# A change to a kernel

A Trainium2 kernel in Tile for eight cores. Each change is traced through the code before it is run; then its result is given, and at the end why.

## The inputs

From the reference program:

~~~python
kernel_name = 'mk_perceiver_d1_seqx_r2_09b28c'
~~~

The reference program's inputs, by name, type and shape, before any split over the cores:

~~~text
x: bfloat16 [8, 128, 512]
ctx_1024: bfloat16 [8, 2048, 512]
L0_xattn_Wq: bfloat16 [512, 512]
L0_xattn_Wk: bfloat16 [512, 512]
L0_xattn_Wv: bfloat16 [512, 512]
L0_xattn_Wo: bfloat16 [512, 512]
L0_xattn_bo: bfloat16 [512]
L0_attn_wq: bfloat16 [512, 1024]
L0_attn_wk_down: bfloat16 [512, 64]
L0_attn_wv_down: bfloat16 [512, 64]
L0_attn_wk_up: bfloat16 [32, 128]
L0_attn_wv_up: bfloat16 [32, 128]
L0_attn_wo: bfloat16 [1024, 512]
L0_ffn_Wg: bfloat16 [512, 8]
L0_ffn_Wu: bfloat16 [8, 512, 1024]
L0_ffn_Wd: bfloat16 [8, 1024, 512]
L0_ffn_W1: bfloat16 [512, 1024]
L0_ffn_W2: bfloat16 [1024, 512]
~~~

## The kernel

This version passes the check below.

~~~python
from concourse import mybir
import concourse.bass as bass
from concourse import masks
from concourse.libnrt import PhysicalAddress
from concourse.replica_groups import get_dma_mask_from_physical, logical_to_physical_core_id
AF = mybir.ActivationFunctionType
ALU = mybir.AluOpType
AX = mybir.AxisListType
BF = mybir.dt.bfloat16
F32 = mybir.dt.float32
RANK = ("core_a", "core_b", "hbm")
def input_shard_spec():
    return {"x": (RANK, None, None), "ctx_1024": (RANK, None, None)}
def kernel(tc, ins, outs):
    nc = tc.nc
    out = outs[0]
    from contextlib import ExitStack
    with ExitStack() as es:
        cst = es.enter_context(tc.tile_pool(name="cst", bufs=1))
        wts = es.enter_context(tc.tile_pool(name="wts", bufs=1))
        wk = es.enter_context(tc.tile_pool(name="wk", bufs=2))
        pp = es.enter_context(tc.psum_pool(name="pp", bufs=1))
        class Banks:
            def __init__(self, ids):
                self.ids, self.i = ids, 0
            def tile(self, shape, dt, name=None):
                b = self.ids[self.i % len(self.ids)]
                self.i += 1
                return pp.tile(shape, dt, name=f"bank{b}")
        pm, ps = Banks([0, 1]), Banks([2, 3, 4, 5])
        x_bf = cst.tile([128, 512], BF, name="x_bf")
        def wload(name, key, k, n, eng=nc.sync, src=None):
            t = wts.tile([128, k, n], BF, name=name)
            s = ins[key][:, :] if src is None else src
            eng.dma_start(out=t[:], in_=s.rearrange("(k p) n -> p k n", p=128))
            return t
        exp_ = es.enter_context(tc.tile_pool(name="exp_", bufs=10))
        big = tc.tile_pool(name="big", bufs=1)
        bigp = big.__enter__()
        ctx = ins["ctx_1024"]
        ctxT = [None] * 4
        def load_ctx(c, parts=1):
            ctxT[c] = bigp.tile([128, 4, 512], BF, name="ctxT", bufs=4)
            w = 512 // parts
            for i in range(parts):
                nc.sync.dma_start_transpose(out=ctxT[c][:, :, i * w:(i + 1) * w],
                                            in_=ctx[0, c * 512 + i * w:c * 512 + (i + 1) * w, :])
        def wbig(name, key, eng, parts=1):
            t = bigp.tile([128, 4, 512], BF, name=name)
            w = 512 // parts
            for i in range(parts):
                eng.dma_start(out=t[:, :, i * w:(i + 1) * w],
                              in_=ins[key][:, i * w:(i + 1) * w].rearrange("(k p) n -> p k n", p=128))
            return t
        wk_t = wbig("wk_t", "L0_xattn_Wk", nc.scalar, 2)
        load_ctx(0, 2)
        nc.sync.dma_start(out=x_bf[:], in_=ins["x"].rearrange("o n d -> (o n) d"))
        wv_t = wbig("wv_t", "L0_xattn_Wv", nc.sync)
        wq_t = wbig("wq_t", "L0_xattn_Wq", nc.sync)
        for c in range(1, 4):
            load_ctx(c)
        seq = [("L0_ffn_W1", None, 4), ("L0_ffn_W2", None, 8)]
        for e in range(8):
            seq += [("L0_ffn_Wu", e, 4), ("L0_ffn_Wd", e, 8)]
        ffw = []
        def load_ffn(pool, tag, cnt):
            for _ in range(cnt):
                key, e, k = seq[len(ffw)]
                t = pool.tile([128, k, 4096 // k], BF, name=tag)
                src = ins[key][:, :] if e is None else ins[key][e]
                nc.sync.dma_start(out=t[:], in_=src.rearrange("(k p) n -> p k n", p=128))
                ffw.append(t)
        wo_t = wload("wo_t", "L0_xattn_Wo", 4, 512)
        bo_t = cst.tile([128, 512], BF, name="bo_t")
        nc.gpsimd.memset(bo_t[:], 0.0)
        sel0 = cst.tile([128, 128], BF, name="sel0")
        nc.gpsimd.memset(sel0[:], 0.0)
        nc.gpsimd.memset(sel0[0:1, :], 1.0)
        nc.sync.dma_start(out=bo_t[0:1, :], in_=ins["L0_xattn_bo"].rearrange("(o d) -> o d", o=1))
        awq_t = wload("awq_t", "L0_attn_wq", 4, 1024)
        dn_t = wts.tile([128, 4, 128], BF, name="dn_t")
        nc.sync.dma_start(out=dn_t[:, :, 0:64], in_=ins["L0_attn_wk_down"].rearrange("(k p) n -> p k n", p=128))
        nc.sync.dma_start(out=dn_t[:, :, 64:128], in_=ins["L0_attn_wv_down"].rearrange("(k p) n -> p k n", p=128))
        kup = wts.tile([128, 2, 128], BF, name="kup")
        vup = wts.tile([128, 2, 128], BF, name="vup")
        nc.gpsimd.memset(kup[:], 0.0)
        nc.gpsimd.memset(vup[:], 0.0)
        for g in range(2):
            nc.sync.dma_start(out=kup[g * 32:(g + 1) * 32, g, :], in_=ins["L0_attn_wk_up"][:, :])
            nc.sync.dma_start(out=vup[64 + g * 32:64 + (g + 1) * 32, g, :], in_=ins["L0_attn_wv_up"][:, :])
        awo_t = wload("awo_t", "L0_attn_wo", 8, 512)
        wg_t = wload("wg_t", "L0_ffn_Wg", 4, 8)
        load_ffn(exp_, "fw", 10)
        ident = cst.tile([128, 128], BF, name="ident")
        masks.make_identity(nc, ident[:])
        cmask = cst.tile([128, 4, 128], BF, name="cmask")
        nc.gpsimd.memset(cmask[:], 0.0)
        nc.gpsimd.affine_select(out=cmask[:], in_=cmask[:], pattern=[[0, 4], [1, 128]],
                                compare_op=ALU.is_ge, fill=-1e30, base=0, channel_multiplier=-1)
        nc.scalar.preload_act_table_set("natural_log_exp_and_others")
        zw = cst.tile([128, 512], BF, name="zw")
        nc.vector.memset(zw[:], 0.0)
        eps = cst.tile([128, 1], F32, name="eps")
        nc.vector.memset(eps[:], 1e-5)
        ones = cst.tile([128, 128], BF, name="ones")
        nc.vector.memset(ones[:], 1.0)
        iota = cst.tile([128, 256], F32, name="iota")
        nc.gpsimd.iota(iota[:], pattern=[[1, 256]], base=0, channel_multiplier=0,
                       allow_small_or_imprecise_dtypes=True)
        tri = cst.tile([128, 128], BF, name="tri")
        nc.gpsimd.memset(tri[:], 1.0)
        nc.gpsimd.affine_select(out=tri[:], in_=tri[:], pattern=[[1, 128]],
                                compare_op=ALU.is_gt, fill=0.0, base=0, channel_multiplier=-1)
        wz = pm.tile([128, 512], F32, name="mm")
        def warm(dst, rhs, n=1):
            for _ in range(n):
                nc.tensor.matmul(dst, zw[:, 0:128], rhs, start=True, stop=True, skip_group_check=True)
        warm(wz[:], zw[:], 8)
        def stats(srcs):
            st = wk.tile([128, 2, 6], F32, name="ln_st")
            for i, sr_ in enumerate(srcs):
                nc.vector.bn_stats(st[:, i, :], sr_)
            mv = wk.tile([128, 2], F32, name="ln_mv")
            nc.vector.bn_aggr(mv[:], st[:, 0:len(srcs), :].rearrange("p a b -> p (a b)"))
            lv = wk.tile([128, 1], F32, name="ln_lv")
            nc.scalar.activation(lv[:], mv[:, 1:2], AF.Ln, bias=eps[:])
            rs = wk.tile([128, 1], F32, name="ln_rs")
            nc.scalar.activation(rs[:], lv[:], AF.Exp, scale=-0.5)
            return mv, rs
        def norm_t(srcs, name):
            mv, rs = stats(srcs)
            xc = cst.tile([128, 512], BF, name=name + "c")
            nmean = wk.tile([128, 1], F32, name="nmean")
            nc.vector.tensor_scalar_mul(nmean[:], mv[:, 0:1], -1.0)
            nc.vector.tensor_scalar(out=xc[:, 0:256], in0=srcs[0], scalar1=mv[:, 0:1], scalar2=None, op0=ALU.subtract)
            nc.scalar.activation(xc[:, 256:512], srcs[1], AF.Identity, bias=nmean[:])
            dg = wk.tile([128, 128], BF, name="dg")
            nc.vector.tensor_scalar(out=dg[:], in0=ident[:], scalar1=rs[:], scalar2=None, op0=ALU.mult)
            o = cst.tile([128, 4, 128], BF, name=name + "T")
            for i in range(2):
                t = pm.tile([128, 2, 128], F32, name="mm")
                for j in range(2):
                    k = i * 2 + j
                    nc.tensor.matmul(t[:, j, :], xc[:, k * 128:(k + 1) * 128], dg[:], start=True, stop=True)
                if i == 0:
                    nc.scalar.copy(o[:, 0:2, :], t[:])
                else:
                    nc.vector.tensor_copy(o[:, 2:4, :], t[:])
            return xc, rs, o
        qT = cst.tile([128, 4, 128], BF, name="qT")
        mv0, rs0 = stats([x_bf[:]])
        xln = cst.tile([128, 512], BF, name="xln")
        nc.vector.tensor_scalar(out=xln[:], in0=x_bf[:], scalar1=mv0[:, 0:1], scalar2=rs0[:],
                                op0=ALU.subtract, op1=ALU.mult)
        xlnT = cst.tile([128, 4, 128], BF, name="xlnT")
        def xtrans():
            t = pm.tile([128, 4, 128], BF, name="mm")
            for k in range(4):
                nc.tensor.transpose(t[:, k, :], xln[:, k * 128:(k + 1) * 128], ident[:])
            nc.scalar.copy(xlnT[:], t[:])
        def qproj():
            for i in range(2):
                qp = ps.tile([128, 2, 128], F32, name="sp")
                for jj in range(2):
                    j = i * 2 + jj
                    for k in range(4):
                        nc.tensor.matmul(qp[:, jj, :], wq_t[:, k, j * 128:(j + 1) * 128], xlnT[:, k, :],
                                         start=(k == 0), stop=(k == 3))
                if i == 0:
                    nc.vector.tensor_copy(qT[:, 0:2, :], qp[:])
                else:
                    nc.scalar.copy(qT[:, 2:4, :], qp[:])
        oacc = [pp.tile([128, 4, 65], F32, name=f"bank{6 + i}") for i in range(2)]
        KTs, vas, pts = {}, {}, {}
        def kproj(c, js, parts=1):
            if c not in KTs:
                KTs[c] = bigp.tile([128, 4, 512], BF, name="KT", bufs=2)
            w = 512 // parts
            kps = [(pm if c else ps).tile([128, 512], F32, name="mm") for j in js]
            for i in range(parts):
                for j, kp in zip(js, kps):
                    for k in range(4):
                        nc.tensor.matmul(kp[:, i * w:(i + 1) * w], wk_t[:, k, j * 128:(j + 1) * 128],
                                         ctxT[c][:, k, i * w:(i + 1) * w], start=(k == 0), stop=(k == 3))
            for j, kp in zip(js, kps):
                if c == 0 and j in (1, 2):
                    nc.scalar.copy(KTs[c][:, j, :], kp[:])
                else:
                    nc.vector.tensor_copy(KTs[c][:, j, :], kp[:])
        def vproj(m):
            c, u = divmod(m, 4)
            if u == 0:
                vas[c] = bigp.tile([128, 4, 8, 65], BF, name="va", bufs=2)
                nc.gpsimd.memset(vas[c][:, :, :, 64:65], 1.0)
            vp = pm.tile([128, 8, 64], F32, name="mm")
            for k in range(4):
                nc.tensor.matmul(vp[:], ctxT[c][:, k, u * 128:(u + 1) * 128], wv_t[:, k, :],
                                 start=(k == 0), stop=(k == 3))
            if m in (0, 4):
                nc.scalar.copy(vas[c][:, u, :, 0:64], vp[:])
            else:
                nc.vector.tensor_copy(vas[c][:, u, :, 0:64], vp[:])
        def scores(ms):
            for m in ms:
                pts[m] = wk.tile([128, 2, 4, 128], BF, name="pt", bufs=4)
            sps = {m: [ps.tile([128, 4, 128], F32, name="sp") for _ in range(2)] for m in ms}
            for m in ms:
                c, u = divmod(m, 4)
                for j in range(4):
                    for par in range(2):
                        r = slice(par * 64, par * 64 + 64)
                        nc.tensor.matmul(sps[m][par][:, j, :], KTs[c][r, j, u * 128:(u + 1) * 128], qT[r, j, :],
                                         start=True, stop=True)
            for m in ms:
                for par in range(2):
                    nc.scalar.activation(pts[m][:, par], sps[m][par][:], AF.Exp, scale=0.125)
        def pv(m):
            c, u = divmod(m, 4)
            for h in range(8):
                nc.tensor.matmul(oacc[h // 4][:, h % 4, :], pts[m][:, h % 2, h // 2, :], vas[c][:, u, h, :],
                                 start=(m == 0 and h % 4 == 0), stop=(m == 15), skip_group_check=True)
        ET = mybir.EngineType
        region = tc.manual_schedule(engines={ET.PE})
        region.__enter__()
        kproj(0, [0, 1], 2)
        kproj(0, [2])
        kproj(0, [3])
        xtrans()
        vproj(0)
        vproj(1)
        qproj()
        vproj(2)
        vproj(3)
        K, V = (lambda c, j: lambda: kproj(c, [j])), (lambda m: lambda: vproj(m))
        work = [[K(1, 0), K(1, 1)], [K(1, 2), K(1, 3), V(4)],
                [V(5), K(2, 0), K(2, 1)], [V(6), K(2, 2), K(2, 3), V(7)],
                [V(8), K(3, 0), K(3, 1), V(9)], [V(10), K(3, 2), K(3, 3), V(11)],
                [V(12), V(13), V(14)], [V(15)]]
        for p in range(8):
            scores([2 * p, 2 * p + 1])
            for i, item in enumerate(work[p]):
                item()
                left = len(work[p]) - 1 - i
                if 0 < p < 7 and left < 2:
                    pv(2 * p - 1 - left)
            if p == 7:
                pv(12)
                pv(13)
        res = []
        for i in range(2):
            res.append(pp.tile([128, 256], F32, name=f"bank{i}"))
            nc.tensor.matmul(res[i][:], ident[:], x_bf[:, i * 256:i * 256 + 256], start=True, stop=False,
                             skip_group_check=True)
            nc.tensor.matmul(res[i][:], sel0[:], bo_t[:, i * 256:i * 256 + 256], start=False, stop=False,
                             skip_group_check=True)
            if i == 0:
                pv(14)
                pv(15)
        pm, ps = Banks([2, 3]), Banks([4, 5, 6, 7])
        big.__exit__(None, None, None)
        late_cm = tc.tile_pool(name="late", bufs=5, reuse_waits="tile")
        late = late_cm.__enter__()
        pidt = cst.tile([1, 1], mybir.dt.int32, name="pidt")
        nc.gpsimd.tensor_copy(pidt[:], iota[0:1, bass.ds(nc.gpsimd.partition_id(), 1)])
        load_ffn(late, "fl", 5)
        region.__exit__(None, None, None)
        region = tc.manual_schedule(engines={ET.PE, ET.DVE, ET.Activation})
        region.__enter__()
        rs = wk.tile([128, 8, 1], F32, name="rs")
        on = cst.tile([128, 8, 64], BF, name="on")
        for i in range(2):
            nc.vector.reciprocal(rs[:, i * 4:i * 4 + 4, :], oacc[i][:, :, 64:65])
        for j in range(4):
            hs, src = slice(2 * j, 2 * j + 2), oacc[j // 2][:, j % 2 * 2:j % 2 * 2 + 2, :]
            nc.vector.tensor_tensor(out=on[:, hs, :], in0=src[:, :, 0:64],
                                    in1=rs[:, hs, :].broadcast_to([128, 2, 64]), op=ALU.mult)
        H = [slice(0, 256), slice(256, 512)]
        onf = on[:].rearrange("p h d -> p (h d)")
        wz = pm.tile([128, 512], F32, name="mm")
        warm(wz[:], zw[:], 1)
        oT = cst.tile([128, 4, 128], BF, name="oT")
        for k in range(4):
            t = ps.tile([128, 128], BF, name="sp")
            nc.tensor.transpose(t[:], onf[:, k * 128:(k + 1) * 128], ident[:])
            (nc.scalar.copy if k < 2 else nc.vector.tensor_copy)(oT[:, k, :], t[:])
        for k in range(4):
            for i in range(2):
                nc.tensor.matmul(res[i][:], oT[:, k, :], wo_t[:, k, H[i]], start=False, stop=(k == 3),
                                 skip_group_check=True)
        wz = pm.tile([128, 512], F32, name="mm")
        warm(wz[:], oT[:].rearrange("p a b -> p (a b)"), 5)
        spm = []
        for g in range(2):
            sp = ps.tile([128, 4, 128], F32, name="sp")
            nc.tensor.matmul(sp[:], ident[:], cmask[:], start=True, stop=False, skip_group_check=True)
            spm.append(sp)
        _, _, x1T = norm_t([r[:] for r in res], "x1")
        lat = pm.tile([128, 128], F32, name="mm")
        for k in range(4):
            nc.tensor.matmul(lat[:], dn_t[:, k, :], x1T[:, k, :], start=(k == 0), stop=(k == 3))
        latT = cst.tile([128, 128], BF, name="latT")
        nc.vector.tensor_copy(latT[:], lat[:])
        q2 = cst.tile([128, 8, 128], BF, name="q2")
        kvs = cst.tile([128, 4, 128], BF, name="kvs")
        def q2mm(dst, h):
            for k in range(4):
                nc.tensor.matmul(dst, awq_t[:, k, h * 128:(h + 1) * 128], x1T[:, k, :], start=(k == 0), stop=(k == 3))
        p2s = []
        def scores2(g):
            for i in range(g + 1):
                w = 4 // (g + 1)
                ws = slice(i * w, i * w + w)
                nc.tensor.matmul(spm[g][:, ws, :], kvs[:, g, :], q2[:, g * 4 + i * w:g * 4 + i * w + w, :],
                                 start=False, stop=True, skip_group_check=True)
            p2 = wk.tile([128, 4, 128], BF, name="p2")
            nc.scalar.activation(p2[:], spm[g][:], AF.Exp, scale=float(128 ** -0.5))
            p2s.append(p2)
        qq = [ps.tile([128, 4, 128], F32, name="sp") for _ in range(2)]
        for h in range(4):
            q2mm(qq[0][:, h, :], h)
        nc.scalar.copy(q2[:, 0:4, :], qq[0][:])
        kk = pm.tile([128, 2, 128], F32, name="mm")
        for g2 in range(2):
            nc.tensor.matmul(kk[:, g2, :], kup[:, g2, :], latT[:], start=True, stop=True)
        nc.vector.tensor_copy(kvs[:, 0:2, :], kk[:])
        vv = pm.tile([128, 2, 128], F32, name="mm")
        nc.tensor.matmul(vv[:], latT[:], vup[:], start=True, stop=True)
        nc.vector.tensor_copy(kvs[:, 2:4, :], vv[:])
        qb = pm.tile([128, 2, 128], F32, name="mm")
        for h in range(4, 6):
            q2mm(qq[1][:, h - 4, :], h)
        nc.scalar.copy(q2[:, 4:6, :], qq[1][:, 0:2, :])
        for h in range(6, 8):
            q2mm(qb[:, h - 6, :], h)
        nc.vector.tensor_copy(q2[:, 6:8, :], qb[:])
        scores2(0)
        wz = pm.tile([128, 512], F32, name="mm")
        warm(wz[:], q2[:, 0:4, :], 1)
        scores2(1)
        yn = cst.tile([128, 8, 128], BF, name="yn")
        yT = cst.tile([128, 8, 128], BF, name="yT")
        r2 = cst.tile([128, 8, 1], F32, name="r2")
        def pv2(g):
            p2 = p2s[g]
            hs = slice(g * 4, g * 4 + 4)
            sm = pm.tile([128, 4, 1], F32, name="mm")
            for hh in range(4):
                nc.tensor.matmul(sm[:, hh, :], p2[:, hh, :], ones[:, 0:1], start=True, stop=True)
            nc.vector.reciprocal(r2[:, hs, :], sm[:])
            yps2 = []
            for i in range(2):
                yp = ps.tile([128, 2, 128], F32, name="sp")
                h0 = g * 4 + i * 2
                for j in range(2):
                    nc.tensor.matmul(yp[:, j, :], p2[:, i * 2 + j, :], kvs[:, 2 + g, :], start=True, stop=True)
                yps2.append(yp)
                for h in range(h0, h0 + 2) if i == 0 else ():
                    nc.vector.tensor_tensor(out=yn[:, h:h + 1, :], in0=yp[:, h - h0:h - h0 + 1, :],
                                            in1=r2[:, h:h + 1, :].broadcast_to([128, 1, 128]), op=ALU.mult)
            return yps2[1]
        def yscale(g, yp):
            for j in range(2):
                h = g * 4 + 2 + j
                nc.scalar.activation(yn[:, h, :], yp[:, j, :], AF.Copy, scale=r2[:, h, :])
        def ytrans(h, n, eng, banks=None):
            t = (banks or pm).tile([128, n, 128], BF, name="mm")
            for j in range(n):
                nc.tensor.transpose(t[:, j, :], yn[:, h + j, :], ident[:])
            eng(yT[:, h:h + n, :], t[:])
        def awo(k, i):
            nc.tensor.matmul(res[i][:], yT[:, k, :], awo_t[:, k, H[i]], start=False, stop=(k == 7),
                             skip_group_check=True)
        ps.i += 2
        yscale(0, pv2(0))
        wz = pm.tile([128, 512], F32, name="mm")
        warm(wz[:], p2s[0][:], 1)
        y1 = pv2(1)
        ytrans(0, 1, nc.scalar.copy)
        ytrans(1, 1, nc.scalar.copy)
        yscale(1, y1)
        ytrans(2, 2, nc.vector.tensor_copy, ps)
        for k in range(2):
            awo(k, 0), awo(k, 1)
        ytrans(4, 2, nc.scalar.copy)
        ytrans(6, 2, nc.vector.tensor_copy)
        for k in range(2, 6):
            awo(k, 0), awo(k, 1)
        for i in range(2):
            for k in range(6, 8):
                awo(k, i)
        wz = pm.tile([128, 512], F32, name="mm")
        warm(wz[:], yT[:, 4:8, :], 6)
        x2c, rs2, x2T = norm_t([r[:] for r in res], "x2")
        gl = wk.tile([128, 1], F32, name="gl")
        nc.scalar.activation(gl[:], x2T[:, 0, 0:1], AF.Gelu)
        x2n = cst.tile([128, 512], BF, name="x2n")
        nc.gpsimd.tensor_scalar(out=x2n[:], in0=x2c[:], scalar1=rs2[:], scalar2=None, op0=ALU.mult)
        def router(xT):
            lg = pm.tile([128, 8], F32, name="mm")
            for k in range(4):
                nc.tensor.matmul(lg[:], xT[:, k, :], wg_t[:, k, :], start=(k == 0), stop=(k == 3))
            return lg
        def top2(lg):
            mx = wk.tile([128, 8], F32, name="mx")
            nc.vector.max(out=mx[:], in_=lg[:])
            mi = wk.tile([128, 8], mybir.dt.uint32, name="mi")
            nc.vector.max_index(out=mi[:], in_max=mx[:], in_values=lg[:])
            mif = wk.tile([128, 2], F32, name="mif")
            nc.vector.tensor_copy(mif[:], mi[:, 0:2])
            return mx, mif
        def gate(mx):
            df = wk.tile([128, 1], F32, name="df")
            nc.vector.tensor_tensor(out=df[:], in0=mx[:, 0:1], in1=mx[:, 1:2], op=ALU.subtract)
            nc.scalar.activation(df[:], df[:], AF.Tanh, scale=0.5)
            cw = wk.tile([128, 2], F32, name="cw")
            nc.vector.tensor_scalar(out=cw[:, 0:1], in0=df[:], scalar1=0.5, scalar2=0.5, op0=ALU.mult, op1=ALU.add)
            nc.vector.tensor_scalar(out=cw[:, 1:2], in0=df[:], scalar1=-0.5, scalar2=0.5, op0=ALU.mult, op1=ALU.add)
            return cw
        lg = router(x2T)
        hTs, srs, xes = {}, {}, {}
        def up(e, f, rhs, hps):
            i, ff = divmod(f, 4)
            if ff == 0:
                hps.append(ps.tile([128, 4, 128], F32, name="sp"))
            u_t = ffw[2 * e + 2]
            o_ = hps[i][:, ff, :]
            for k in range(4):
                r_ = rhs[:, k, 0:128]
                if e >= 0:
                    nc.tensor.matmul(o_.shape_from_register(srs[e]), u_t[:, k, f * 128:(f + 1) * 128],
                                     r_.shape_from_register(srs[e]), start=(k == 0), stop=(k == 3))
                else:
                    nc.tensor.matmul(o_, u_t[:, k, f * 128:(f + 1) * 128], r_, start=(k == 0), stop=(k == 3))
            if ff == 3:
                if i == 0:
                    hTs[e] = wk.tile([128, 8, 128], BF, name="hT", bufs=4)
                ho = hTs[e][:, i * 4:(i + 1) * 4, :]
                if e >= 0:
                    sa = nc.scalar.shape_register(0)
                    nc.scalar.activation(ho.shape_from_register(sa), hps[i][:].shape_from_register(sa), AF.Gelu)
                else:
                    nc.scalar.activation(ho, hps[i][:], AF.Gelu)
        hps = []
        for f in range(5):
            up(-1, f, x2T, hps)
        mx, mif = top2(lg)
        mk1 = wk.tile([128, 8], BF, name="mk1")
        nc.vector.tensor_scalar(out=mk1[:], in0=iota[:, 0:8], scalar1=mif[:, 0:1], scalar2=None, op0=ALU.is_equal)
        mk = wk.tile([128, 8], BF, name="mk")
        nc.vector.scalar_tensor_tensor(out=mk[:], in0=iota[:, 0:8], scalar=mif[:, 1:2], in1=mk1[:],
                                       op0=ALU.is_equal, op1=ALU.add)
        dt_ = pm.tile([128, 8], F32, name="mm")
        nc.tensor.matmul(dt_[:], tri[:], mk[:], start=True, stop=False, skip_group_check=True)
        for e in range(7):
            nc.tensor.matmul(dt_[:, e + 1:8], ones[:], mk[:, e:e + 1].broadcast_to([128, 7 - e]),
                             start=False, stop=(e == 6), skip_group_check=True)
        ct = pm.tile([128, 16], F32, name="mm")
        nc.tensor.matmul(ct[0:1, 0:8], ones[:, 0:1], mk[:], start=True, stop=False, skip_group_check=True)
        for e in range(7):
            nc.tensor.matmul(ct[0:1, 9 + e:16], ones[:, 0:1], mk[:, e:e + 1].broadcast_to([128, 7 - e]),
                             start=False, stop=(e == 6), skip_group_check=True)
        for f in range(5, 8):
            up(-1, f, x2T, hps)
        dst = wk.tile([128, 2], F32, name="dst")
        junk = wk.tile([128, 8], F32, name="junk")
        for i in range(2):
            nc.vector.scalar_tensor_tensor(out=junk[:], in0=iota[:, 0:8], scalar=mif[:, i:i + 1], in1=dt_[:],
                                           op0=ALU.is_equal, op1=ALU.mult, accum_out=dst[:, i:i + 1])
        cti = wk.tile([1, 16], mybir.dt.int32, name="cti")
        nc.vector.tensor_scalar(out=cti[0:1, 0:8], in0=ct[0:1, 0:8], scalar1=40.0, scalar2=128.0, op0=ALU.max,
                                op1=ALU.min)
        nc.vector.tensor_scalar(out=cti[0:1, 9:16], in0=ct[0:1, 9:16], scalar1=256.0, scalar2=None, op0=ALU.min)
        P1 = wk.tile([128, 256], BF, name="P1", bufs=1)
        nc.vector.tensor_scalar(out=P1[:], in0=iota[:], scalar1=dst[:, 0:1], scalar2=None, op0=ALU.is_equal)
        P = wk.tile([128, 256], BF, name="P", bufs=1)
        nc.vector.scalar_tensor_tensor(out=P[:], in0=iota[:], scalar=dst[:, 1:2], in1=P1[:],
                                       op0=ALU.is_equal, op1=ALU.add)
        cw = gate(mx)
        o_v = []
        def shared_down(f):
            for i in range(2):
                nc.tensor.matmul(res[i][:], hTs[-1][:, f, :], ffw[1][:, f, H[i]], start=False, stop=False,
                                 skip_group_check=True)
        def multi_load(eng, lo, hi, mn, mxv):
            return nc.values_load_multi_w_load_instructions(cti[0:1, lo:hi], [eng], min_val=mn, max_val=mxv,
                                                            skip_runtime_bounds_check_because="clamped above")[1]
        for f in range(2):
            shared_down(f)
        n_r = multi_load(ET.PE, 0, 8, 40, 128)
        xcT = cst.tile([128, 4, 384], BF, name="xcT")
        nc.gpsimd.memset(xcT[:, :, 256:384], 0.0)
        xps = []
        for i in range(2):
            xp = pm.tile([128, 2, 256], F32, name="mm")
            for kk in range(2):
                k = i * 2 + kk
                nc.tensor.matmul(xp[:, kk, :], x2n[:, k * 128:(k + 1) * 128], P[:], start=True, stop=True)
            xps.append(xp)
        for c in range(2):
            cs = slice(c * 128, c * 128 + 128)
            nc.scalar.copy(xcT[:, 0:2, cs], xps[0][:, :, cs])
            nc.vector.tensor_copy(xcT[:, 2:4, cs], xps[1][:, :, cs])
        for f in range(2, 4):
            shared_down(f)
        ycT = cst.tile([128, 4, 384], BF, name="ycT")
        BLK = [range(0, 2), range(2, 4)]
        C = [slice(b[0] * 128, b[-1] * 128 + 128) for b in BLK]
        LAG = 2
        yps = []
        for b in BLK:
            yp = pm.tile([128, len(b), 128], F32, name="mm")
            nc.tensor.matmul(yp[:].rearrange("p a b -> p (a b)"), zw[:, 0:128], zw[:, 0:len(b) * 128], start=True, stop=True)
            yps.append(yp)
        def expert_up(e):
            if len(ffw) < 18:
                load_ffn(exp_, "fw", min(2, 18 - len(ffw)))
            srs[e] = nc.tensor.shape_register(e)
            nc.tensor.move_shape([srs[e]], [[(1, n_r[e])]])
            nc.scalar.move_shape([nc.scalar.shape_register(0)], [[(128, 4), (1, n_a[e])]])
            if e == 0:
                xe = xcT
                o_v.append(0)
            else:
                if e == 1:
                    o_v[1:] = multi_load(ET.DVE, 9, 16, 0, 256)
                xe = wk.tile([128, 4, 128], BF, name="xe", bufs=3)
                nc.vector.tensor_copy(xe[:], xcT[:, :, bass.ds(o_v[e], 128)])
            hps = []
            for f in range(8):
                up(e, f, xe, hps)
                if e == 7 and f == 3:
                    down(6, 0, yps[0])
        def down(e, h, y):
            d_t = ffw[2 * e + 3]
            for jj, j in enumerate(BLK[h]):
                for f in range(8):
                    nc.tensor.matmul(y[:, jj, :].shape_from_register(srs[e]), d_t[:, f, j * 128:(j + 1) * 128],
                                     hTs[e][:, f, :].shape_from_register(srs[e]), start=(f == 0), stop=(f == 7))
            sl = slice(0, 128) if e == 0 else bass.ds(o_v[e], 128)
            nc.vector.tensor_copy(ycT[:, 2 * h:2 * h + 2, sl], y[:])
        region.__exit__(None, None, None)
        region = tc.manual_schedule(engines={ET.PE, ET.Activation})
        region.__enter__()
        n_a = multi_load(ET.Activation, 0, 8, 40, 128)
        expert_up(0)
        Pab = []
        for i in range(2):
            Pab.append(wk.tile([128, 256], BF, name=f"Pw{i}", bufs=1))
            nc.gpsimd.tensor_scalar(out=Pab[i][:], in0=iota[:], scalar1=dst[:, i:i + 1], scalar2=cw[:, i:i + 1],
                                    op0=ALU.is_equal, op1=ALU.mult)
        Pw = wk.tile([128, 256], BF, name="Pw", bufs=1)
        nc.gpsimd.tensor_tensor(out=Pw[:], in0=Pab[0][:], in1=Pab[1][:], op=ALU.add)
        PwT = cst.tile([128, 2, 128], BF, name="PwT")
        for e in range(1, 8):
            expert_up(e)
            if e < 5:
                shared_down(e + 3)
            if e < 7:
                down(e - 1, 0, yps[0])
            if e > LAG:
                down(e - 1 - LAG, 1, yps[1])
            if e == 1:
                rr = wk.tile([128, 16], F32, name="rr")
                nc.vector.tensor_copy(rr[:, 0:8], rs[:].rearrange("p a b -> p (a b)"))
                nc.vector.tensor_copy(rr[:, 8:16], r2[:].rearrange("p a b -> p (a b)"))
                okl = wk.tile([128, 16], F32, name="okl")
                nc.vector.tensor_scalar(out=okl[:], in0=rr[:], scalar1=1e-15, scalar2=None, op0=ALU.is_ge)
                okc = wk.tile([128, 1], F32, name="okc")
                nc.vector.scalar_tensor_tensor(out=rr[:], in0=rr[:], scalar=1e15, in1=okl[:], op0=ALU.is_le, op1=ALU.mult,
                                               accum_out=okc[:])
                okb = wk.tile([128, 1], BF, name="okb")
                nc.vector.tensor_copy(okb[:], okc[:])
            if e == 4:
                fl = ps.tile([128, 1], F32, name="sp")
                nc.tensor.matmul(fl[0:1, :], ones[:, 0:1], okb[:], start=True, stop=True)
                fli = wk.tile([1, 1], mybir.dt.int32, name="fli")
                nc.vector.tensor_scalar(out=fli[:], in0=fl[0:1, :], scalar1=2047.5, scalar2=None, op0=ALU.is_lt)
            if e == 2:
                rank = nc.values_load(pidt[0:1, 0:1], engines=[ET.SP, ET.Activation], min_val=0, max_val=7,
                                      skip_runtime_bounds_check_because="a core index")
            if e == 3:
                t = ps.tile([128, 2, 128], BF, name="sp")
                for i in range(2):
                    nc.tensor.transpose(t[:, i, :], Pw[:, i * 128:(i + 1) * 128], ident[:])
                nc.scalar.copy(PwT[:], t[:])
        every = [exp_.tile([128, 8, len(b) * 128], BF, name="fw") for b in BLK]
        y7 = [ps.tile([128, 2, 128], F32, name="sp") for _ in range(2)]
        for y in y7:
            nc.vector.memset(y[:], 0.0)
        fins = [wk.tile([128, 256], BF, name=f"fin{h}", bufs=1) for h in range(2)]
        ycs = [wk.tile([128, 2, 256], BF, name=f"ycs{h}", bufs=1) for h in range(2)]
        def back(b, h, eng):
            t = ps.tile([128, 2, 128], BF, name="sp")
            for jj, j in enumerate(BLK[h]):
                nc.tensor.transpose(t[:, jj, :], ycT[:, j, b * 128:(b + 1) * 128], ident[:])
            eng(ycs[h][:, b, :].rearrange("p (j d) -> p j d", d=128), t[:])
        def scatter(h):
            for b in range(2):
                nc.tensor.matmul(res[h][:], PwT[:, b, :], ycs[h][:, b, :], start=False, stop=(b == 1),
                                 skip_group_check=True)
            nc.scalar.copy(fins[h][:], res[h][:])
        back(0, 0, nc.scalar.copy)
        down(7, 0, y7[0])
        down(5, 1, yps[1])
        down(6, 1, yps[0])
        back(1, 0, nc.scalar.copy)
        down(7, 1, y7[1])
        scatter(0)
        back(0, 1, nc.scalar.copy)
        back(1, 1, nc.vector.tensor_copy)
        scatter(1)
        unsafe = nc.values_load(fli[0:1, 0:1], min_val=0, max_val=1, skip_runtime_bounds_check_because="0 or 1 by construction")
        late_cm.__exit__(None, None, None)
        with tc.If(unsafe > 0, preferred_fallthrough_block=False), tc.tile_pool(name="sl", bufs=1) as sl:
            pm = ps = Banks([2, 3, 4, 5, 6, 7])
            ctxS = sl.tile([128, 4, 2048], BF, name="A")
            for m in range(16):
                cx = sl.tile([128, 512], BF, name="cx", bufs=2)
                nc.sync.dma_start(out=cx[:], in_=ctx[0, m * 128:(m + 1) * 128, :])
                t = pm.tile([128, 4, 128], BF)
                for k in range(4):
                    nc.tensor.transpose(t[:, k, :], cx[:, k * 128:(k + 1) * 128], ident[:])
                nc.vector.tensor_copy(ctxS[:, :, m * 128:(m + 1) * 128], t[:])
            wkv = sl.tile([128, 8, 512], BF, name="B")
            for i, key in enumerate(("L0_xattn_Wk", "L0_xattn_Wv")):
                nc.sync.dma_start(out=wkv[:, i * 4:i * 4 + 4, :], in_=ins[key].rearrange("(k p) n -> p k n", p=128))
            on = cst.tile([128, 8, 64], BF, name="on")
            def shifted_exp(blocks, scale, n, pdst):
                nb = len(blocks)
                mxs = sl.tile([128, 4], F32, name="mxs", bufs=2)
                for i, b in enumerate(blocks):
                    nc.vector.reduce_max(out=mxs[:, i:i + 1], in_=b, axis=AX.X)
                neg = sl.tile([128, 1], F32, name="neg", bufs=2)
                nc.vector.reduce_max(out=neg[:], in_=mxs[:, 0:nb], axis=AX.X)
                nc.vector.tensor_scalar_mul(neg[:], neg[:], -scale)
                sms = sl.tile([128, 4], F32, name="sms", bufs=2)
                for i, b in enumerate(blocks):
                    nc.scalar.activation(pdst[:, i * n:(i + 1) * n], b, AF.Exp, bias=neg[:], scale=scale,
                                         accum_out=sms[:, i:i + 1])
                inv = sl.tile([128, 1], F32, name="inv", bufs=2)
                nc.vector.reduce_sum(out=inv[:], in_=sms[:, 0:nb], axis=AX.X)
                nc.vector.reciprocal(inv[:], inv[:])
                return inv
            for j in range(4):
                KTs_, Vs = ([wk.tile([128, 8, 128], BF, name="hT", bufs=4) for _ in range(2)] for _ in range(2))
                for c in range(4):
                    kp = pm.tile([128, 512], F32)
                    for k in range(4):
                        nc.tensor.matmul(kp[:], wkv[:, k, j * 128:(j + 1) * 128], ctxS[:, k, c * 512:(c + 1) * 512],
                                         start=(k == 0), stop=(k == 3))
                    nc.vector.tensor_copy(KTs_[c // 2][:, c % 2 * 4:c % 2 * 4 + 4, :],
                                          kp[:].rearrange("p (a b) -> p a b", b=128))
                    vp = pm.tile([128, 4, 128], F32)
                    for u in range(4):
                        m = c * 4 + u
                        for k in range(4):
                            nc.tensor.matmul(vp[:, u, :], ctxS[:, k, m * 128:(m + 1) * 128],
                                             wkv[:, 4 + k, j * 128:(j + 1) * 128], start=(k == 0), stop=(k == 3))
                    nc.scalar.copy(Vs[c // 2][:, c % 2 * 4:c % 2 * 4 + 4, :], vp[:])
                for par in range(2):
                    r = slice(par * 64, par * 64 + 64)
                    blocks = []
                    for c in range(4):
                        b = pm.tile([128, 512], F32)
                        nc.tensor.matmul(b[:], qT[r, j, :], KTs_[c // 2][r, c % 2 * 4:c % 2 * 4 + 4, :], start=True, stop=True)
                        blocks.append(b[:])
                    P_ = sl.tile([128, 2048], BF, name="P_")
                    inv = shifted_exp(blocks, 0.125, 512, P_)
                    o_ps = pp.tile([128, 64], F32, name="bank0")
                    for c in range(4):
                        t = pm.tile([128, 4, 128], BF)
                        for u in range(4):
                            m = c * 4 + u
                            nc.tensor.transpose(t[:, u, :], P_[:, m * 128:(m + 1) * 128], ident[:])
                        PT = sl.tile([128, 4, 128], BF, name="PT", bufs=2)
                        nc.vector.tensor_copy(PT[:], t[:])
                        for u in range(4):
                            m = c * 4 + u
                            nc.tensor.matmul(o_ps[:], PT[:, u, :], Vs[m // 8][:, m % 8, r], start=(m == 0), stop=(m == 15))
                    nc.scalar.activation(on[:, 2 * j + par, :], o_ps[:], AF.Copy, scale=inv[:])
            def tblocks(src, n, name):
                o = cst.tile([128, n, 128], BF, name=name)
                for i in range(0, n, 4):
                    t = pm.tile([128, 4, 128], BF)
                    for k in range(4):
                        nc.tensor.transpose(t[:, k, :], src[:, (i + k) * 128:(i + k + 1) * 128], ident[:])
                    nc.vector.tensor_copy(o[:, i:i + 4, :], t[:])
                return o
            oT = tblocks(on[:].rearrange("p h d -> p (h d)"), 4, "oT")
            res = [pp.tile([128, 256], F32, name=f"bank{i}") for i in range(2)]
            for i in range(2):
                nc.tensor.matmul(res[i][:], ident[:], x_bf[:, H[i]], start=True, stop=False, skip_group_check=True)
                nc.tensor.matmul(res[i][:], sel0[:], bo_t[:, H[i]], start=False, stop=False, skip_group_check=True)
                for k in range(4):
                    nc.tensor.matmul(res[i][:], oT[:, k, :], wo_t[:, k, H[i]], start=False, stop=(k == 3),
                                     skip_group_check=True)
            _, _, x1T = norm_t([r[:] for r in res], "x1")
            lat = pm.tile([128, 128], F32)
            for k in range(4):
                nc.tensor.matmul(lat[:], dn_t[:, k, :], x1T[:, k, :], start=(k == 0), stop=(k == 3))
            latT = cst.tile([128, 128], BF, name="latT")
            nc.vector.tensor_copy(latT[:], lat[:])
            kvp = pm.tile([128, 4, 128], F32)
            for g in range(2):
                nc.tensor.matmul(kvp[:, g, :], kup[:, g, :], latT[:], start=True, stop=True)
            nc.tensor.matmul(kvp[:, 2:4, :], latT[:], vup[:], start=True, stop=True)
            kvs = cst.tile([128, 4, 128], BF, name="kvs")
            nc.vector.tensor_copy(kvs[:], kvp[:])
            cmn = sl.tile([128, 128], BF, name="cmn")
            nc.gpsimd.memset(cmn[:], 0.0)
            nc.gpsimd.affine_select(out=cmn[:], in_=cmn[:], pattern=[[-1, 128]], compare_op=ALU.is_ge, fill=-1e30,
                                    base=0, channel_multiplier=1)
            yn = cst.tile([128, 8, 128], BF, name="yn")
            for h in range(8):
                qp = pm.tile([128, 128], F32)
                for k in range(4):
                    nc.tensor.matmul(qp[:], awq_t[:, k, h * 128:(h + 1) * 128], x1T[:, k, :], start=(k == 0),
                                     stop=(k == 3))
                qh = sl.tile([128, 128], BF, name="qh", bufs=2)
                nc.vector.tensor_copy(qh[:], qp[:])
                b = pm.tile([128, 128], F32)
                nc.tensor.matmul(b[:], ident[:], cmn[:], start=True, stop=False)
                nc.tensor.matmul(b[:], qh[:], kvs[:, h // 4, :], start=False, stop=True)
                ph = sl.tile([128, 128], BF, name="ph", bufs=2)
                inv = shifted_exp([b[:]], float(128 ** -0.5), 128, ph)
                t = pm.tile([128, 128], BF)
                nc.tensor.transpose(t[:], ph[:], ident[:])
                phT = sl.tile([128, 128], BF, name="phT", bufs=2)
                nc.vector.tensor_copy(phT[:], t[:])
                yp = pm.tile([128, 128], F32)
                nc.tensor.matmul(yp[:], phT[:], kvs[:, 2 + h // 4, :], start=True, stop=True)
                nc.scalar.activation(yn[:, h, :], yp[:], AF.Copy, scale=inv[:])
            yT = tblocks(yn[:].rearrange("p h d -> p (h d)"), 8, "yT")
            for i in range(2):
                for k in range(8):
                    nc.tensor.matmul(res[i][:], yT[:, k, :], awo_t[:, k, H[i]], start=False, stop=(k == 7),
                                     skip_group_check=True)
            _, _, x2T = norm_t([r[:] for r in res], "x2")
            mx, mif = top2(router(x2T))
            cw = gate(mx)
            cwe = sl.tile([128, 8], F32, name="cwe")
            cwt = sl.tile([128, 8], F32, name="cwt")
            nc.vector.tensor_scalar(out=cwt[:], in0=iota[:, 0:8], scalar1=mif[:, 0:1], scalar2=cw[:, 0:1],
                                    op0=ALU.is_equal, op1=ALU.mult)
            nc.vector.tensor_scalar(out=cwe[:], in0=iota[:, 0:8], scalar1=mif[:, 1:2], scalar2=cw[:, 1:2],
                                    op0=ALU.is_equal, op1=ALU.mult)
            nc.vector.tensor_tensor(out=cwe[:], in0=cwe[:], in1=cwt[:], op=ALU.add)
            acc = sl.tile([128, 512], F32, name="acc")
            for i in range(2):
                nc.vector.tensor_copy(acc[:, H[i]], res[i][:])
            for e in range(-1, 8):
                ws = []
                for i, tag in enumerate("AB"):
                    key, ee, k = seq[2 * e + 2 + i]
                    w_ = sl.tile([128, k, 4096 // k], BF, name=tag)
                    nc.sync.dma_start(out=w_[:], in_=(ins[key][:, :] if ee is None else ins[key][ee]).rearrange(
                        "(k p) n -> p k n", p=128))
                    ws.append(w_)
                hT_ = wk.tile([128, 8, 128], BF, name="hT", bufs=4)
                for i in range(2):
                    hp = pm.tile([128, 4, 128], F32)
                    for ff in range(4):
                        f = i * 4 + ff
                        for k in range(4):
                            nc.tensor.matmul(hp[:, ff, :], ws[0][:, k, f * 128:(f + 1) * 128], x2T[:, k, :],
                                             start=(k == 0), stop=(k == 3))
                    nc.scalar.activation(hT_[:, i * 4:i * 4 + 4, :], hp[:], AF.Gelu)
                yp = pm.tile([128, 512], F32)
                for f in range(8):
                    nc.tensor.matmul(yp[:], hT_[:, f, :], ws[1][:, f, :], start=(f == 0), stop=(f == 7))
                nc.vector.scalar_tensor_tensor(out=acc[:], in0=yp[:], scalar=1.0 if e < 0 else cwe[:, e:e + 1],
                                               in1=acc[:], op0=ALU.mult, op1=ALU.add)
            for h in range(2):
                nc.gpsimd.tensor_copy(fins[h][:], acc[:, C[h]])
        GROUPS = [range(1, 4), range(4, 6), range(6, 8)]
        NG = len(GROUPS)
        group = {r: i for i, g in enumerate(GROUPS) for r in g}
        with tc.collective(replica_groups=[list(range(8))], shared_outs=[every[0][:], every[1][:]], sems=2 * NG) as cc:
            for arm in tc.SwitchCoreId([ET.Pool]):
                first, me = arm.logical - arm.logical % 8, arm.logical % 8
                phys = [logical_to_physical_core_id(first + r, arm.node_id_4 & 1, trn_type="TRN2") for r in range(8)]
                emask = [get_dma_mask_from_physical(p, phys[0]) for p in phys]
                if me == 0:
                    cc.wait_entry_barrier(synchronizes=[every[0][:], every[1][:]])
                    for h in range(2):
                        for g in range(NG):
                            cc.wait_inc(cc.sems[NG * h + g], sum(bin(emask[r]).count("1") for r in GROUPS[g]),
                                        acquire=[every[h][:, GROUPS[g][0]:GROUPS[g][-1] + 1, :]])
                    continue
                to = PhysicalAddress.from_phys(phys[0])
                for h in range(2):
                    cc.remote_dma(every[h][:, me, :], fins[h][:], remote_sem=cc.sems[NG * h + group[me]],
                                  pid=to.pnc, routing_id=to.rid, dma_engine_mask=emask[me])
        region.__exit__(None, None, None)
        ov = out.rearrange("r p f -> p r f")
        with tc.If(rank == 0):
            for h in range(2):
                nc.sync.dma_start(out=ov[:, 0, C[h]], in_=fins[h][:])
            for h in range(2):
                for i, g in enumerate(GROUPS):
                    sl = slice(g[0], g[-1] + 1)
                    (nc.scalar if i else nc.sync).dma_start(out=ov[:, sl, C[h]], in_=every[h][:, sl, :])
~~~

## The check

Each version is built for the chip and then run in the instruction-level simulator with its race detector on. The run must end, and the outputs must be finite and agree with the reference within bounds. A version can fail by a data race, a semaphore race, a deadlock, NaN or inf, wrong values, a read of memory that it has not written, or a refusal by the build. The simulator fills memory that was never written with NaN and refuses most reads of bytes that still belong to an earlier tile. Tile gives a tile its slot at its first write; tiles of one tag take their slots in the order in which the code first writes them, while other ready work may be reordered; a deadlock over slots is found when the kernel is built.

## Change 1, to the kernel above

~~~diff
--- before.py
+++ after.py
@@ -104,6 +104,9 @@
         nc.vector.memset(eps[:], 1e-5)
         ones = cst.tile([128, 128], BF, name="ones")
         nc.vector.memset(ones[:], 1.0)
+        low = cst.tile([1, 7], F32, name="low")
+        nc.vector.memset(low[:], 0.0)
+        nc.vector.memset(low[:, 6:7], 128.0)
         iota = cst.tile([128, 256], F32, name="iota")
         nc.gpsimd.iota(iota[:], pattern=[[1, 256]], base=0, channel_multiplier=0,
                        allow_small_or_imprecise_dtypes=True)
@@ -433,7 +436,7 @@
                     nc.tensor.matmul(o_, u_t[:, k, f * 128:(f + 1) * 128], r_, start=(k == 0), stop=(k == 3))
             if ff == 3:
                 if i == 0:
-                    hTs[e] = wk.tile([128, 8, 128], BF, name="hT", bufs=4)
+                    hTs[e] = wk.tile([128, 8, 128], BF, name="hT", bufs=5)
                 ho = hTs[e][:, i * 4:(i + 1) * 4, :]
                 if e >= 0:
                     sa = nc.scalar.shape_register(0)
@@ -469,7 +472,8 @@
         cti = wk.tile([1, 16], mybir.dt.int32, name="cti")
         nc.vector.tensor_scalar(out=cti[0:1, 0:8], in0=ct[0:1, 0:8], scalar1=40.0, scalar2=128.0, op0=ALU.max,
                                 op1=ALU.min)
-        nc.vector.tensor_scalar(out=cti[0:1, 9:16], in0=ct[0:1, 9:16], scalar1=256.0, scalar2=None, op0=ALU.min)
+        nc.vector.scalar_tensor_tensor(out=cti[0:1, 9:16], in0=ct[0:1, 9:16], scalar=256.0, in1=low[:],
+                                       op0=ALU.min, op1=ALU.max)
         P1 = wk.tile([128, 256], BF, name="P1", bufs=1)
         nc.vector.tensor_scalar(out=P1[:], in0=iota[:], scalar1=dst[:, 0:1], scalar2=None, op0=ALU.is_equal)
         P = wk.tile([128, 256], BF, name="P", bufs=1)
@@ -505,7 +509,7 @@
         ycT = cst.tile([128, 4, 384], BF, name="ycT")
         BLK = [range(0, 2), range(2, 4)]
         C = [slice(b[0] * 128, b[-1] * 128 + 128) for b in BLK]
-        LAG = 2
+        LAG = 3
         yps = []
         for b in BLK:
             yp = pm.tile([128, len(b), 128], F32, name="mm")
@@ -522,7 +526,7 @@
                 o_v.append(0)
             else:
                 if e == 1:
-                    o_v[1:] = multi_load(ET.DVE, 9, 16, 0, 256)
+                    o_v[1:] = [*multi_load(ET.DVE, 9, 15, 0, 256), *multi_load(ET.DVE, 15, 16, 128, 256)]
                 xe = wk.tile([128, 4, 128], BF, name="xe", bufs=3)
                 nc.vector.tensor_copy(xe[:], xcT[:, :, bass.ds(o_v[e], 128)])
             hps = []
@@ -530,14 +534,14 @@
                 up(e, f, xe, hps)
                 if e == 7 and f == 3:
                     down(6, 0, yps[0])
-        def down(e, h, y):
+        def down(e, h, y, js=(0, 1)):
             d_t = ffw[2 * e + 3]
-            for jj, j in enumerate(BLK[h]):
+            for jj, j in enumerate(BLK[h][js[0]:js[-1] + 1]):
                 for f in range(8):
                     nc.tensor.matmul(y[:, jj, :].shape_from_register(srs[e]), d_t[:, f, j * 128:(j + 1) * 128],
                                      hTs[e][:, f, :].shape_from_register(srs[e]), start=(f == 0), stop=(f == 7))
             sl = slice(0, 128) if e == 0 else bass.ds(o_v[e], 128)
-            nc.vector.tensor_copy(ycT[:, 2 * h:2 * h + 2, sl], y[:])
+            nc.vector.tensor_copy(ycT[:, 2 * h + js[0]:2 * h + js[-1] + 1, sl], y[:])
         region.__exit__(None, None, None)
         region = tc.manual_schedule(engines={ET.PE, ET.Activation})
         region.__enter__()
@@ -584,8 +588,9 @@
                     nc.tensor.transpose(t[:, i, :], Pw[:, i * 128:(i + 1) * 128], ident[:])
                 nc.scalar.copy(PwT[:], t[:])
         every = [exp_.tile([128, 8, len(b) * 128], BF, name="fw") for b in BLK]
-        y7 = [ps.tile([128, 2, 128], F32, name="sp") for _ in range(2)]
-        for y in y7:
+        y7 = [ps.tile([128, 2, 128], F32, name="sp"), ps.tile([128, 1, 128], F32, name="sp")]
+        y7.append(yps[0][:, 0:1, :])
+        for y in y7[:2]:
             nc.vector.memset(y[:], 0.0)
         fins = [wk.tile([128, 256], BF, name=f"fin{h}", bufs=1) for h in range(2)]
         ycs = [wk.tile([128, 2, 256], BF, name=f"ycs{h}", bufs=1) for h in range(2)]
@@ -601,11 +606,13 @@
             nc.scalar.copy(fins[h][:], res[h][:])
         back(0, 0, nc.scalar.copy)
         down(7, 0, y7[0])
-        down(5, 1, yps[1])
-        down(6, 1, yps[0])
+        down(4, 1, yps[1])
+        down(5, 1, yps[0])
         back(1, 0, nc.scalar.copy)
-        down(7, 1, y7[1])
+        down(6, 1, yps[1])
         scatter(0)
+        down(7, 1, y7[1], (0,))
+        down(7, 1, y7[2], (1,))
         back(0, 1, nc.scalar.copy)
         back(1, 1, nc.vector.tensor_copy)
         scatter(1)
@@ -642,7 +649,7 @@
                 nc.vector.reciprocal(inv[:], inv[:])
                 return inv
             for j in range(4):
-                KTs_, Vs = ([wk.tile([128, 8, 128], BF, name="hT", bufs=4) for _ in range(2)] for _ in range(2))
+                KTs_, Vs = ([wk.tile([128, 8, 128], BF, name="hT", bufs=5) for _ in range(2)] for _ in range(2))
                 for c in range(4):
                     kp = pm.tile([128, 512], F32)
                     for k in range(4):
@@ -756,7 +763,7 @@
                     nc.sync.dma_start(out=w_[:], in_=(ins[key][:, :] if ee is None else ins[key][ee]).rearrange(
                         "(k p) n -> p k n", p=128))
                     ws.append(w_)
-                hT_ = wk.tile([128, 8, 128], BF, name="hT", bufs=4)
+                hT_ = wk.tile([128, 8, 128], BF, name="hT", bufs=5)
                 for i in range(2):
                     hp = pm.tile([128, 4, 128], F32)
                     for ff in range(4):
~~~

### Trace

Step 1. The hunks in order.
- `low`: a new `[1, 7]` F32 tile in `cst`, filled by two DVE memsets: 0.0, then 128.0 at `[:, 6:7]`.
- Tag `hT` in `wk`: bufs 4 becomes 5, here and in two places in the `If`.
- `cti[0:1, 9:16]` is now a `scalar_tensor_tensor` of PSUM `ct`, immediate 256.0 and SBUF `low` (min, then max).
- `LAG` goes from 2 to 3.
- The DVE offsets come from two loads, 9:15 (bounds 0..256) and 15:16 (bounds 128..256).
- `down` gains `js`, which selects column blocks of `ycT` and of `d_t`.
- `y7` becomes a `[128,2,128]` tile, a `[128,1,128]` tile and the view `yps[0][:, 0:1, :]`; only the first two get a memset.
- The tail is reordered: downs 4, 5 and 6 of half 1, then `scatter(0)`, then down 7 of half 1 in two parts.

Step 2. `low` and the new operand. Both memsets name the tile before any read, and the second overlaps the first, so Tile orders them. The new instruction has `in0=ct[0:1, 9:16]` in PSUM and `in1=low[:]` in SBUF, so only one tensor input is in PSUM. The Trainium skill's PSUM page warns that a second PSUM input would read as zeros; that does not occur. Shapes are 1x7 on all three sides, start partition is 0, and the int32 output goes to SBUF as in the `tensor_scalar` it replaces. Legal.

Step 3. Does the floor of 128 alter a value? The loop `ct[0:1, 9 + e:16]` adds count e to columns 9+e..15, so column 15 holds the counts of experts 0..6. There are 128 tokens with two different experts each, so the counts sum to 256 and none exceeds 128. Column 15 is therefore 256 - n7, at least 128. The floor is neutral and the bound 128..256 is true.

Step 4. Indices of the loads. `o_v` is `[0]`; `o_v[1:]` receives six values from columns 9..14 (experts 1..6) and one from column 15 (expert 7), eight entries in all. The largest slice is 256+128 = 384, the width of `xcT` and `ycT`.

Step 5. Space. `hT` grows by 2048 bytes per partition and `low` by 32 with padding; the sum looks near the limit, so it is added up with 32-byte rounding.
- `cst`: sixteen tiles of 1024 = 16384; five of 256 = 1280; `q2`, `yn`, `yT` = 6144; `xcT`, `ycT` = 6144; `PwT` 512; `eps`, `pidt`, `r2`, `low` = 128. Total 30592.
- `wts`: 4096+8192+1024+512+512+8192+64 = 22592.
- `wk`: eighteen small tags 1152; `ln_st`, `cti`, `rr`, `okl` 512; `dg` 512; `pt` 8192; `p2` 2048; `hT` 10240; `P1`, `P`, `Pw0`, `Pw1`, `Pw` 2560; `xe` 3072; `fin` 1024; `ycs` 2048. Total 31360.
- `exp_`: 10 x 8192 = 81920.
- These make 166464. `big` adds 16384+12288+8192+8320 = 45184, giving 211648.

The skill's SBUF page gives 224 KiB less 16 KiB, or 212992 bytes. About 1344 bytes remain. `late` (40960) and `sl` (under 38000) are each smaller than `big`. It fits, though any reserve the builder keeps beyond that is not printed.

Step 6. Can the `hT` slots deadlock PE against ACT? Tiles -1, 0, 1, 2, 3 take the five slots. Tile 4 is first written by the Gelu in `expert_up(4)`. Tile -1 is last read by `shared_down(7)` at e=4, and tile 0 by `down(0, 1)` at e=4, since `e > LAG` first holds there. Both follow the `up(4)` matmuls on PE. Do those matmuls, or anything before the release, need Gelu 4? `up(4)` writes two `ps` banks, last used by e=2; `down(3, 0)` needs tile 3, which has its slot. So PE reaches the releases. Tile 5 takes the other slot freed at e=4; tile 6 the slot of tile 1 (`down(1,1)`, e=5); tile 7 that of tile 2 (e=6). No cycle arises.

Step 7. Weights. With the later lag, `ffw[3]` is freed at e=4. The three extra `fw` loads can take `ffw[0]` after the shared up, `ffw[2]` after `up(0)`, and `ffw[4]` after `up(1)`. Nothing those releases need depends on the new loads (indices 15..17 serve experts 6 and 7). `every` comes after them in tag order, when more slots are free.

Step 8. `ps` banks in the tail. The index is 10 after `ps.i += 2`. `pv2` uses 10..13, `ytrans` 14, shared up 15 and 16, and experts 0..3 use 17..24. Then `t` is 25, expert 4 is 26 and 27, `fl` 28, and experts 5..7 use 29..34. `y7[0]` is 35 (bank 7), `y7[1]` 36 (bank 4), and the four `back` tiles are 37..40 (banks 5, 6, 7, 4). Bank 7 is reused by `back(0,1)` after `down(7,0)` has been copied out, and bank 4 by `back(1,1)` after `down(7,1,y7[1],(0,))`. Both uses precede in PE order, so no bank waits on a later one.

Step 9. Expert order for half 1. Junk columns beyond n_e must be overwritten by the next expert. The loop gives 0 at e=4, 1 at e=5, 2 at e=6, 3 at e=7; the tail gives 4, 5, 6, 7. Ascending and complete. Half 0 is unchanged. Writes to `ycT` overlap as dynamic slices, so Tile keeps their order.

Step 10. `down` with `js`. For `(0,)`: `BLK[1][0:1]` is j=2, jj=0, written to `ycT[:, 2:3]`. For `(1,)`: `BLK[1][1:2]` is j=3, jj=0, written to `ycT[:, 3:4]`. Sources are `[128,1,128]` in both. The default gives 2h..2h+2 as before.

Step 11. `y7[2]` gets no memset: is anything unwritten read? `yps[0]` was filled whole by the `zw` matmul and later by downs up to `down(5,1)`, so stale columns are finite. They land at or past o7+n7 = 256, and `back` reads only 0..255. The matmul's `start` clears bits over that bank, but no other group is open there. Its write must follow the DVE copy of `down(5,1)`; this is the same tile, so Tile inserts that wait.

Step 12. `yps` alternation and `scatter(0)`. `yps[1]` carries downs 3, 4, 6; `yps[0]` carries 6 (half 0), 5 and 7. Each overwrite follows a tracked copy. `scatter(0)` needs `ycs[0]`, both blocks of which come from `back(0,0)` and `back(1,0)`, issued earlier. With the new bound, `back(0,0)` (columns 0..127) and the expert 7 copy are treated as disjoint, and by step 3 they are.

Step 13. Weighing. No fault was found. The riskiest new access is the matmul into `yps[0]` through `y7[2]`; it is closed by `y7.append(yps[0][:, 0:1, :])`, which keeps it on the tracked tile, and by the 256-column limit in `back`. The remaining doubt is the space margin of about 1.3 KiB, which points at H if anything. The forecast is a pass.

Verdict before the run: it passes the check (chance of passing: 86 in 100).

### Result

The version passed the check.

## Why change 1 passed

A near version read memory that it had not written, or went out of bounds:

~~~text
concourse.bass_interp.WorkerFailure: Worker process crashed during simulation: 1 (exit code 1), 2 (exit code 1), 3 (exit code 1), 4 (exit code 1), 5 (exit code 1), 6 (exit code 1), 7 (exit code 1), 8 (exit code 1)
Worker 1 raised RuntimeError: Attempt to read data for psum tensor bank2_1850 (id: 134) accessed memory that's potentially conflicting with
- bank2_1187 (line 29, id: 112)
(The other workers' errors are in this exception's `raised`, and on stderr.)
~~~

From that version to this one:

~~~diff
--- before.py
+++ after.py
@@ -590,5 +590,5 @@
         every = [exp_.tile([128, 8, len(b) * 128], BF, name="fw") for b in BLK]
         y7 = [ps.tile([128, 2, 128], F32, name="sp"), ps.tile([128, 1, 128], F32, name="sp")]
-        y7.append(pm.tile([128, 1, 128], F32, name="mm"))
+        y7.append(yps[0][:, 0:1, :])
         for y in y7[:2]:
             nc.vector.memset(y[:], 0.0)
~~~

The easiest place to break was the last half-1 block of expert 7. `down` runs its matmuls with `y[:, jj, :].shape_from_register(srs[e])`, so PE writes only `n_r[7]` columns, a count clamped to 40..128, yet the copy reads all of `y[:]`. Every column past the count must therefore already belong to that tile. `for y in y7[:2]` gives a memset only to the first two tiles.

`y7.append(yps[0][:, 0:1, :])` keeps the third safe: it is a view of a tile filled whole by the `zw` matmul, so the columns past the count hold finite older results, in `ycT` at or past column 256, which `back` does not read.

The near version used `pm.tile([128, 1, 128], F32, name="mm")` there. `pm` alternates banks 2 and 3; counted from its reset, `yps[0]` is draw 24 (bank 2) and the new tile draw 26 (bank 2 again). The new tile got no memset, so its copy read columns still owned by the earlier tile. The message names `bank2_1850` (id 134) against `bank2_1187` (id 112); counted from 1 in code order, the 134th PSUM tile drawn is the new tile and the 112th is `yps[0]`. The rule, that most reads of bytes still belonging to an earlier tile are refused, is stated in the check, and the message shows such a refusal.

On a chip. No chip run of this version is shown, and a pass in the simulator leaves that open.

The trace in hindsight. The forecast was right. Step 11 decided it: "`yps[0]` was filled whole by the `zw` matmul" is the fact the near version lost. It argued finite values, and step 13 added that the view stays on the same tile.

Step 6 is false in "writes two `ps` banks, last used by e=2": expert 4 draws 26 and 27, banks 6 and 7; bank 6 was last drawn by expert 2 (22), but bank 7 by expert 3 (23). The deadlock conclusion stands, as expert 3's `hT` tile holds the fifth slot.

Step 12's "are treated as disjoint" rests on a guess about Tile's handling of the 128..256 bound. The space sum recounts to 211648 bytes, and the result settles that doubt.

To carry over. When a matmul's column count comes from a register and the copy reads the whole PSUM tile, check that each such tile, in particular one newly drawn in a tail, has all its columns written under its own allocation first.
